# Halo buffer initialisation for the causal convolution in a fused Mamba and ternary-FFN kernel on raw Bass semaphores

A Trainium2 kernel in raw Bass, reviewed for correctness before it was run.

## The reference

~~~python
import numpy as np
import jax
import jax.numpy as jnp
def _softmax(x, axis=-1):
    return jax.nn.softmax(x, axis=axis)
def _gelu(x):
    return jax.nn.gelu(x, approximate=True)
def _silu(x):
    return jax.nn.silu(x)
def _sigmoid(x):
    return jax.nn.sigmoid(x)
def _layernorm(x, axis=-1, eps=1e-05):
    m = jnp.mean(x, axis=axis, keepdims=True)
    v = jnp.var(x, axis=axis, keepdims=True)
    return (x - m) / jnp.sqrt(v + eps)
def _scatter_add(tgt, idx, src, axis=0):
    return tgt.at[idx].add(src)
def _segment_sum(src, seg, n):
    return jax.ops.segment_sum(src, seg, n)
kernel_name = 'mk_seq_preln_d1_jaxref_r4_333e51'
def setup_inputs(seed: int=0):
    np.random.seed(seed)
    _w = jnp.asarray
    def _L0_attn_setup():
        import jax, jax.numpy as jnp
        import numpy as np
        D_MODEL, D_STATE, D_CONV, EXPAND, NHEADS, NGROUPS = (256, 16, 4, 2, 8, 1)
        D_INNER = D_MODEL * EXPAND
        HEADDIM = D_INNER // NHEADS
        D_XBC = D_INNER + 2 * NGROUPS * D_STATE
        D_IN_PROJ = 3 * D_INNER + D_XBC + NHEADS
        BATCH, SEQLEN = (2, 512)
        LN_EPS = 1e-05
        def _silu(x):
            return x * jax.nn.sigmoid(x)
        key = jax.random.key(seed)
        ks = jax.random.split(key, 8)
        u = jax.random.normal(ks[0], (BATCH, SEQLEN, D_MODEL), dtype=jnp.float32)
        W_in = jax.random.normal(ks[1], (D_IN_PROJ, D_MODEL), jnp.float32) / np.sqrt(D_MODEL)
        conv_w = jax.random.normal(ks[2], (D_XBC, 1, D_CONV), jnp.float32) / np.sqrt(D_CONV)
        conv_b = jnp.zeros((D_XBC,), jnp.float32)
        dt = jnp.exp(jax.random.uniform(ks[3], (NHEADS,)) * (np.log(0.1) - np.log(0.001)) + np.log(0.001))
        dt_bias = dt + jnp.log(-jnp.expm1(-dt))
        A_log = jnp.log(jax.random.uniform(ks[4], (NHEADS,), minval=0.9, maxval=0.999))
        D_param = jnp.ones((NHEADS,), jnp.float32)
        ln_gamma = jnp.ones((D_INNER,), jnp.float32)
        ln_beta = jnp.zeros((D_INNER,), jnp.float32)
        W_gate = jax.random.normal(ks[5], (D_INNER, D_INNER), jnp.float32) / np.sqrt(D_INNER)
        b_gate = jnp.zeros((D_INNER,), jnp.float32)
        W_out = jax.random.normal(ks[6], (D_MODEL, 2 * D_INNER), jnp.float32) / np.sqrt(2 * D_INNER)
        return dict(u=u, W_in=W_in, conv_w=conv_w, conv_b=conv_b, dt_bias=dt_bias, A_log=A_log, D_param=D_param, ln_gamma=ln_gamma, ln_beta=ln_beta, W_gate=W_gate, b_gate=b_gate, W_out=W_out)
    _L0_attn_in = _L0_attn_setup()
    def _L0_ffn_setup():
        import jax, jax.numpy as jnp
        import numpy as np
        EPS = 1e-06
        LN_EPS = 1e-05
        def _absmean_core(W):
            gamma = jnp.mean(jnp.abs(W)) + EPS
            Ws = W / gamma
            Wq = jnp.sign(Ws) * jnp.minimum(jnp.round(jnp.abs(Ws)), 1.0)
            return (Wq, gamma)
        @jax.custom_vjp
        def absmean(W):
            return _absmean_core(W)[0]
        def _absmean_fwd(W):
            Wq, gamma = _absmean_core(W)
            return (Wq, gamma)
        def _absmean_bwd(gamma, g):
            return (g / gamma,)
        absmean.defvjp(_absmean_fwd, _absmean_bwd)
        def layernorm(x, w, b, eps=LN_EPS):
            mu = jnp.mean(x, axis=-1, keepdims=True)
            var = jnp.mean((x - mu) ** 2, axis=-1, keepdims=True)
            return (x - mu) * jax.lax.rsqrt(var + eps) * w + b
        key = jax.random.key(seed)
        k1, k2, k3 = jax.random.split(key, 3)
        d, h = (256, 1024)
        B, T = (8, 512)
        return {'x': jax.random.normal(k1, (B, T, d), jnp.float32), 'W_fc': jax.random.normal(k2, (h, d), jnp.float32), 'ln_w': jnp.ones((h,), jnp.float32), 'ln_b': jnp.zeros((h,), jnp.float32), 'W_proj': jax.random.normal(k3, (d, h), jnp.float32)}
    _L0_ffn_in = _L0_ffn_setup()
    _d = {'L0_attn_u': _L0_attn_in['u'], 'L0_attn_W_in': _L0_attn_in['W_in'], 'L0_attn_conv_w': _L0_attn_in['conv_w'], 'L0_attn_conv_b': _L0_attn_in['conv_b'], 'L0_attn_dt_bias': _L0_attn_in['dt_bias'], 'L0_attn_A_log': _L0_attn_in['A_log'], 'L0_attn_D_param': _L0_attn_in['D_param'], 'L0_attn_ln_gamma': _L0_attn_in['ln_gamma'], 'L0_attn_ln_beta': _L0_attn_in['ln_beta'], 'L0_attn_W_gate': _L0_attn_in['W_gate'], 'L0_attn_b_gate': _L0_attn_in['b_gate'], 'L0_attn_W_out': _L0_attn_in['W_out'], 'L0_ffn_W_fc': _L0_ffn_in['W_fc'], 'L0_ffn_ln_w': _L0_ffn_in['ln_w'], 'L0_ffn_ln_b': _L0_ffn_in['ln_b'], 'L0_ffn_W_proj': _L0_ffn_in['W_proj']}
    _x0 = _d['L0_attn_u']
    _d['L0_attn_u'] = jax.random.normal(jax.random.fold_in(jax.random.key(seed), 1), (8, 1024, 256), dtype=_x0.dtype)
    del _x0
    return _d
def reference(L0_attn_u, L0_attn_W_in, L0_attn_conv_w, L0_attn_conv_b, L0_attn_dt_bias, L0_attn_A_log, L0_attn_D_param, L0_attn_ln_gamma, L0_attn_ln_beta, L0_attn_W_gate, L0_attn_b_gate, L0_attn_W_out, L0_ffn_W_fc, L0_ffn_ln_w, L0_ffn_ln_b, L0_ffn_W_proj):
    def _L0_attn_ref(u, W_in, conv_w, conv_b, dt_bias, A_log, D_param, ln_gamma, ln_beta, W_gate, b_gate, W_out):
        import jax, jax.numpy as jnp
        import numpy as np
        D_MODEL, D_STATE, D_CONV, EXPAND, NHEADS, NGROUPS = (256, 16, 4, 2, 8, 1)
        D_INNER = D_MODEL * EXPAND
        HEADDIM = D_INNER // NHEADS
        D_XBC = D_INNER + 2 * NGROUPS * D_STATE
        D_IN_PROJ = 3 * D_INNER + D_XBC + NHEADS
        BATCH, SEQLEN = (2, 512)
        LN_EPS = 1e-05
        def _silu(x):
            return x * jax.nn.sigmoid(x)
        B, L, _ = u.shape
        zxbcdt = u @ W_in.T
        z0 = zxbcdt[..., :D_INNER]
        x0 = zxbcdt[..., D_INNER:2 * D_INNER]
        xBC = zxbcdt[..., 3 * D_INNER:3 * D_INNER + D_XBC]
        dt = jax.nn.softplus(zxbcdt[..., -NHEADS:] + dt_bias)
        A = -jnp.exp(A_log)
        xBC_c = jnp.transpose(xBC, (0, 2, 1))
        xBC_c = jax.lax.conv_general_dilated(xBC_c, conv_w, window_strides=(1,), padding=[(D_CONV - 1, 0)], dimension_numbers=('NCH', 'OIH', 'NCH'), feature_group_count=D_XBC)
        xBC = _silu(jnp.transpose(xBC_c, (0, 2, 1)) + conv_b)
        x = xBC[..., :D_INNER].reshape(B, L, NHEADS, HEADDIM)
        Bm = xBC[..., D_INNER:D_INNER + D_STATE]
        Cm = xBC[..., D_INNER + D_STATE:]
        def step(h, inp):
            x_t, B_t, C_t, dt_t = inp
            dA = jnp.exp(dt_t * A)[:, :, None, None]
            h = dA * h + dt_t[:, :, None, None] * x_t[..., None] * B_t[:, None, None, :]
            y_t = jnp.einsum('bhpn,bn->bhp', h, C_t) + D_param[None, :, None] * x_t
            return (h, y_t)
        h0 = jnp.zeros((B, NHEADS, HEADDIM, D_STATE), u.dtype)
        xs = (jnp.moveaxis(x, 1, 0), jnp.moveaxis(Bm, 1, 0), jnp.moveaxis(Cm, 1, 0), jnp.moveaxis(dt, 1, 0))
        _, y = jax.lax.scan(step, h0, xs)
        y = jnp.moveaxis(y, 0, 1).reshape(B, L, D_INNER)
        mu = y.mean(-1, keepdims=True)
        var = ((y - mu) ** 2).mean(-1, keepdims=True)
        y = (y - mu) * jax.lax.rsqrt(var + LN_EPS) * ln_gamma + ln_beta
        gate = jax.nn.sigmoid(y @ W_gate.T + b_gate)
        y = gate * y
        mlp_skip = _silu(z0) * x0
        return jnp.concatenate([mlp_skip, y], axis=-1) @ W_out.T
    def _L0_ffn_ref(x, W_fc, ln_w, ln_b, W_proj):
        import jax, jax.numpy as jnp
        import numpy as np
        EPS = 1e-06
        LN_EPS = 1e-05
        def _absmean_core(W):
            gamma = jnp.mean(jnp.abs(W)) + EPS
            Ws = W / gamma
            Wq = jnp.sign(Ws) * jnp.minimum(jnp.round(jnp.abs(Ws)), 1.0)
            return (Wq, gamma)
        @jax.custom_vjp
        def absmean(W):
            return _absmean_core(W)[0]
        def _absmean_fwd(W):
            Wq, gamma = _absmean_core(W)
            return (Wq, gamma)
        def _absmean_bwd(gamma, g):
            return (g / gamma,)
        absmean.defvjp(_absmean_fwd, _absmean_bwd)
        def layernorm(x, w, b, eps=LN_EPS):
            mu = jnp.mean(x, axis=-1, keepdims=True)
            var = jnp.mean((x - mu) ** 2, axis=-1, keepdims=True)
            return (x - mu) * jax.lax.rsqrt(var + eps) * w + b
        h = jnp.einsum('btd,hd->bth', x, absmean(W_fc))
        h = jax.nn.gelu(h, approximate=False)
        h = layernorm(h, ln_w, ln_b)
        return jnp.einsum('bth,dh->btd', h, absmean(W_proj))
    x = L0_attn_u
    x = x + _L0_attn_ref(_layernorm(x, axis=-1), L0_attn_W_in, L0_attn_conv_w, L0_attn_conv_b, L0_attn_dt_bias, L0_attn_A_log, L0_attn_D_param, L0_attn_ln_gamma, L0_attn_ln_beta, L0_attn_W_gate, L0_attn_b_gate, L0_attn_W_out)
    x = x + _L0_ffn_ref(_layernorm(x, axis=-1), L0_ffn_W_fc, L0_ffn_ln_w, L0_ffn_ln_b, L0_ffn_W_proj)
    return x
_drawn_inputs = setup_inputs
def setup_inputs(seed=0):
    import zlib
    import numpy as np
    out = dict(_drawn_inputs(seed))
    spreads = {'L0_attn_conv_b': (0.0, 0.1),
     'L0_attn_D_param': (1.0, 0.2),
     'L0_attn_ln_gamma': (1.0, 0.2),
     'L0_attn_ln_beta': (0.0, 0.1),
     'L0_attn_b_gate': (0.0, 0.516),
     'L0_ffn_ln_w': (1.0, 0.2),
     'L0_ffn_ln_b': (0.0, 0.1)}
    factors = {'L0_attn_A_log': 8.0}
    for name, (base, spread) in spreads.items():
        noise = np.random.default_rng([zlib.crc32(name.encode()), seed]).standard_normal(out[name].shape)
        drawn = base * np.exp(spread * noise) if base else spread * noise
        out[name] = jnp.asarray(drawn.astype(out[name].dtype))
    for name, factor in factors.items():
        out[name] = (out[name] * factor).astype(out[name].dtype)
    return out
~~~

## The kernel before

This version read memory that it had not written, or went out of bounds:

~~~text
RuntimeError: Attempt to read data for sbuf tensor xbuf (id: 26) accessed memory that's partially uninitialized
~~~

~~~python
from contextlib import ExitStack
import numpy as np
import concourse.bass as bass
import concourse.mybir as mybir
from concourse.alu_op_type import AluOpType as ALU
P = 128
T = 512
NBLK = 16
NCH = 4
DM = 256
DI = 512
SW = 64.0
SMALL = {}
_at = 0
for _n, _w in (("dtb", 8), ("alog", 8), ("dcol", 4), ("lng", 4), ("lnb", 4), ("bg", 4), ("cw", 20), ("cb", 5),
               ("lnw", 8), ("lnbf", 8)):
    SMALL[_n] = (_at, _at + _w)
    _at += _w
NSMALL = _at
class Engine:
    def __init__(self, sem):
        self.sem = sem
        self.count = 0
        self.queue = []
        self.met = {}
    def wait(self, *tokens):
        for t in tokens:
            if t is None:
                continue
            if isinstance(t, list):
                self.wait(*t)
                continue
            sem, value = t
            if self.met.get(id(sem), 0) >= value:
                continue
            self.met[id(sem)] = value
            self.queue.append(lambda e, sem=sem, value=value: e.wait_ge(sem, value))
    def do(self, waits, name, *args, **kw):
        self.wait(*waits)
        self.count += 1
        sem = self.sem
        method = {
            "matmul": lambda e: e.matmul(*args, **kw), "transpose": lambda e: e.transpose(*args, **kw),
            "activation": lambda e: e.activation(*args, **kw),
            "tensor_tensor": lambda e: e.tensor_tensor(*args, **kw),
            "tensor_scalar": lambda e: e.tensor_scalar(*args, **kw),
            "scalar_tensor_tensor": lambda e: e.scalar_tensor_tensor(*args, **kw),
            "tensor_copy": lambda e: e.tensor_copy(*args, **kw), "memset": lambda e: e.memset(*args, **kw),
            "bn_stats": lambda e: e.bn_stats(*args, **kw), "bn_aggr": lambda e: e.bn_aggr(*args, **kw),
        }[name]
        self.queue.append(lambda e: method(e).then_inc(sem, 1))
        return (sem, self.count)
    def quiet(self, name, *args, **kw):
        if name == "matmul":
            self.queue.append(lambda e: e.matmul(*args, **kw))
        else:
            self.queue.append(lambda e: e.transpose(*args, **kw))
    def dma(self, waits, sem, value, out, in_):
        self.wait(*waits)
        self.queue.append(lambda e: e.dma_start(out, in_).then_inc(sem, 16))
        return (sem, value)
def build(nc, x_d, small_d, const_d, win_d, wg_d, wout_d, wfc_d, wpj_d, out_d):
    f32 = mybir.dt.float32
    f16 = mybir.dt.float16
    ACT = mybir.ActivationFunctionType
    ctx = ExitStack()
    with ctx:
        def sb(name, shape, dt=f32):
            return ctx.enter_context(nc.sbuf_tensor(name, shape, dt))
        def sem(name):
            return ctx.enter_context(nc.semaphore(name))
        PE, V, A, G, SP = (Engine(sem(n)) for n in ("s_pe", "s_dve", "s_act", "s_pool", "s_sp"))
        s_x = [sem(f"s_x{n}") for n in range(3)]
        s_o = [sem(f"s_o{n}") for n in range(2)]
        s_w = [sem(f"s_w{n}") for n in range(7)]
        small = sb("small", [P, NSMALL])
        const = sb("const", [P, 5 * P])
        ident, maskf, smask = const[:, 0:P], const[:, P:2 * P], const[:, 3 * P:4 * P]
        rep = const[0:16, 4 * P:5 * P]
        ul = sb("ul", [P, 2, P], f16)
        upto, after = ul[:, 0, :], ul[:, 1, :]
        def sm(n):
            return small[:, SMALL[n][0]:SMALL[n][1]]
        NIN = 1024 + 512 + 48 + 8
        XS0, BC0, DT0 = 1024, 1536, 1584
        win = sb("win", [P, 2, 2, NIN], f16)
        wg = sb("wg", [P, 2, 4, DI], f16)
        wout = sb("wout", [P, 2, 8, DM], f16)
        wfc = sb("wfc", [P, 2, 1024], f16)
        wpj = sb("wpj", [P, 8, DM], f16)
        r0 = sb("r0", [P, DM])
        aneg = sb("aneg", [P, 8])
        bgh = sb("bgh", [P, 4])
        cws = sb("cws", [P, 5, 4])
        gam = sb("gam", [P, 4])
        x = sb("x", [P, 3, NCH, DM])
        x2 = sb("x2", [P, 2, NCH, DM])
        xn = sb("xn", [P, NCH, DM])
        xnT = sb("xnT", [P, 2, 2, T], f16)
        x3T = sb("x3T", [P, 2, 2, T], f16)
        cat = sb("cat", [P, 2, 2, 4, T], f16)
        caty = sb("caty", [P, 2, 4, T], f16)
        xbuf = sb("xbuf", [P, 5, T + 3])
        cv = sb("cv", [P, 2, 5, T])
        ct = sb("ct", [16, T])
        sz = sb("sz", [P, 2, T])
        Xd = sb("Xd", [P, NCH, T])
        EM = sb("EM", [P, 8, P])
        rh = sb("rh", [P, 2, 8, P], f16)
        ec = sb("ec", [P, T])
        dec = sb("dec", [P, NCH])
        BE = sb("BE", [P, NCH, 8, 16])
        yT = sb("yT", [P, 4, T])
        yhl = sb("yhl", [P, 2, 4, T], f16)
        th = sb("th", [P, T])
        gy = th
        h = sb("h", [P, NCH, 1024])
        hT = sb("hT", [P, 2, 8, T], f16)
        st1 = sb("st1", [P, NCH, 6])
        mv1 = sb("mv1", [P, NCH, 2])
        rs1 = sb("rs1", [P, NCH])
        st3 = sb("st3", [P, NCH, 6])
        mv3 = sb("mv3", [P, NCH, 2])
        rs3 = sb("rs3", [P, NCH])
        sty = sb("sty", [P, NCH, 6])
        mvy = sb("mvy", [P, NCH, 2])
        rsy = sb("rsy", [P, NCH])
        sth = sb("sth", [P, NCH, 2, 6])
        mvh = sb("mvh", [P, NCH, 2])
        rsh = sb("rsh", [P, NCH])
        u = sb("u", [P, 2, NCH, 8])
        dtt = sb("dtt", [P, 6, NCH, 8])
        ahl = sb("ahl", [P, 2, NCH, 8], f16)
        arep = th[:, :].bitcast(f16).rearrange("p (q c e n) -> p q c e n", q=2, c=NCH, e=8)
        esuf = sb("esuf", [P, NCH, 8])
        Gm = sb("Gm", [P, 2, P])
        ones = Gm[:, 0, :]
        S = sb("S", [P, 3, P])
        banks = [ctx.enter_context(nc.psum_tensor(f"bank{n}", [P, T], f32)) for n in range(8)]
        free = [(b, None) for b in banks]
        def take():
            return free.pop(0)
        def give(bank, token):
            free.append((bank, token))
        dn = {}
        x_v = x_d.rearrange("b (i c p) d -> (b i) p c d", c=NCH, p=P)
        out_v = out_d.rearrange("b (i c p) d -> (b i) p c d", c=NCH, p=P)
        def load_x(i):
            return SP.dma([dn.get(("x_read", i - 3))], s_x[i % 3], 16 * (i // 3 + 1), x[:, i % 3, :, :], x_v[i])
        dn["x", 0] = load_x(0)
        tc = SP.dma([], s_w[0], 16, const[:, :], const_d)
        ts = SP.dma([], s_w[1], 16, small[:, :], small_d)
        wst = h[:, :, :].rearrange("p c f -> p (c f)")[:, 0:2 * NIN].rearrange("p (k n) -> p k n", k=2)
        for k in range(2):
            wsrc = win_d[k * P:(k + 1) * P, :]
            for n, (a, b, o) in enumerate(((0, 1024, 0), (1536, 2048, XS0), (2048, 2064, BC0), (2064, 2080, BC0 + 32),
                                           (2080, 2088, DT0))):
                tw = SP.dma([], s_w[2], 16 * (5 * k + n + 1), wst[:, k, o:o + b - a], wsrc[:, a:b])
        wgs, wos = yT[:, :, :], Xd[:, :, :].rearrange("p c t -> p (c t)").rearrange("p (k n) -> p k n", k=8)
        hTf = hT[:, :, :, :].rearrange("p a f t -> p (a f t)").bitcast(f32)
        wfs, wps = hTf[:, 0:2048], hTf[:, 2048:4096]
        twg = SP.dma([], s_w[3], 16, wgs, wg_d.rearrange("(k p) n -> p k n", p=P))
        two = SP.dma([], s_w[4], 16, wos, wout_d.rearrange("(k p) n -> p k n", p=P))
        twf = SP.dma([], s_w[5], 16, wfs.rearrange("p (k n) -> p k n", k=2), wfc_d.rearrange("(k p) n -> p k n", p=P))
        twp = SP.dma([], s_w[6], 16, wps.rearrange("p (k n) -> p k n", k=8), wpj_d.rearrange("(k p) n -> p k n", p=P))
        pad = V.do([], "memset", wst[:, :, BC0 + 16:BC0 + 32], 0.0)
        t_ones = V.do([], "memset", ones, 1.0)
        t_ul = V.do([tc], "tensor_copy", ul[:, :, :], const[:, P:3 * P].rearrange("p (a b) -> p a b", a=2))
        t_cw = V.do([ts], "tensor_scalar", cws[:, :, :], sm("cw").rearrange("p (j k) -> p j k", j=5), 1.0 / SW, None,
                    ALU.mult)
        t_bg = V.do([ts], "tensor_scalar", bgh[:, :], sm("bg"), 0.5, None, ALU.mult)
        a = A.do([tw, pad, ts, tc], "activation", win[:, 0, :, :], wst, ACT.Copy, scale=SW)
        t_win = V.do([a, tw], "scalar_tensor_tensor", win[:, 1, :, :].rearrange("p k n -> p (k n)"),
                     wst.rearrange("p k n -> p (k n)"), SW, win[:, 0, :, :].rearrange("p k n -> p (k n)"),
                     ALU.mult, ALU.subtract)
        dn["h_free"] = t_win
        a = A.do([ts], "activation", aneg[:, :], sm("alog"), ACT.Exp)
        t_an = V.do([a], "tensor_scalar", aneg[:, :], aneg[:, :], -1.0, None, ALU.mult)
        def prep_rest():
            a1 = A.do([twg], "activation", wg[:, 0, :, :], wgs, ACT.Copy, scale=SW)
            dn["wg"] = V.do([a1], "scalar_tensor_tensor", wg[:, 1, :, :].rearrange("p k n -> p (k n)"),
                            wgs.rearrange("p k n -> p (k n)"), SW, wg[:, 0, :, :].rearrange("p k n -> p (k n)"),
                            ALU.mult, ALU.subtract)
            for half, s in ((0, SW), (1, SW / 2)):
                k0 = 4 * half
                a1 = A.do([two], "activation", wout[:, 0, k0:k0 + 4, :], wos[:, k0:k0 + 4, :], ACT.Copy, scale=s)
                dn["wout"] = V.do([a1], "scalar_tensor_tensor",
                                  wout[:, 1, k0:k0 + 4, :].rearrange("p k n -> p (k n)"),
                                  wos[:, k0:k0 + 4, :].rearrange("p k n -> p (k n)"), s,
                                  wout[:, 0, k0:k0 + 4, :].rearrange("p k n -> p (k n)"), ALU.mult, ALU.subtract)
            yield 0
            habs = h[:, 0:2, :].rearrange("p c f -> p (c f)")
            hab2 = h[:, 2:4, :].rearrange("p c f -> p (c f)")
            a1 = A.do([twf, t_win], "activation", habs, wfs, ACT.Abs, accum_out=gam[:, 0:1])
            a2 = A.do([twp], "activation", hab2, wps, ACT.Abs, accum_out=gam[:, 1:2])
            b, f = take()
            m = PE.do([a1, a2, t_ones, f], "matmul", b[:, 0:2], ones, gam[:, 0:2], start=True, stop=True)
            dn["Gm_read", 0] = m
            v = V.do([m], "tensor_scalar", gam[:, 2:4], b[:, 0:2], 1.0 / 262144.0, 1e-6, ALU.mult, ALU.add)
            v = V.do([v], "tensor_scalar", gam[:, 2:4], gam[:, 2:4], 0.5, None, ALU.mult)
            v = V.do([v], "tensor_scalar", gam[:, 0:2], gam[:, 2:4], -1.0, None, ALU.mult)
            give(b, v)
            yield 0
            neg = h[:, 0:2, :].rearrange("p c f -> p (c f)")
            for n, (src, dst) in enumerate(((wfs, wfc[:, :, :].rearrange("p k n -> p (k n)")),
                                            (wps, wpj[:, :, :].rearrange("p k n -> p (k n)")))):
                below = V.do([v, a2], "tensor_scalar", neg, src, gam[:, n:n + 1], None, ALU.is_lt)
                v = V.do([below], "scalar_tensor_tensor", dst, src, gam[:, 2 + n:3 + n], neg, ALU.is_gt, ALU.subtract)
                yield 0
            dn["wq"] = v
            bhl = hT[:, :, 0:2, :].rearrange("p a f t -> p a (f t)").rearrange("p a (k m) -> p a k m", k=8)
            bsrc = sm("lnbf").unsqueeze(2).broadcast_to([P, 8, P])
            v1 = V.do([v], "tensor_copy", bhl[:, 0], bsrc)
            v2 = V.do([v1], "tensor_tensor", bhl[:, 1], bsrc, bhl[:, 0], ALU.subtract)
            b, f = take()
            PE.wait(v1, v2, f)
            for k in range(8):
                for part in range(2):
                    m = PE.do([], "matmul", b[:, 0:DM], bhl[:, part, k, :], wpj[:, k, :],
                              start=(k == 0 and part == 0), stop=(k == 7 and part == 1))
            dn["r0"] = V.do([m], "tensor_copy", r0[:, :], b[:, 0:DM])
            give(b, dn["r0"])
            dn["hT_read"] = m
            dn["h_free"] = v
            yield 0
        mhalf = sb("mhalf", [P, NCH])
        t_mh = V.do([], "memset", mhalf[:, :], -0.5)
        def rsqrt(waits, dst, var):
            v = V.do(waits, "tensor_scalar", dst, var, 1e-5, None, ALU.add)
            return G.do([v, t_mh], "tensor_tensor", dst, dst, mhalf[:, 0:dst.shape[1]], ALU.pow)
        def ln_T(src, src_t, st, mv, rs, dst, key, i):
            for c in range(NCH):
                b1 = V.do([src_t], "bn_stats", st[:, c, :], src[:, c, :])
            for c in range(NCH):
                b2 = V.do([b1], "bn_aggr", mv[:, c, :], st[:, c, :])
            r = rsqrt([b2], rs[:, :], mv[:, :, 1])
            yield 0
            n = [V.do([r, dn.get("xn_read")], "tensor_scalar", xn[:, c, :], src[:, c, :], mv[:, c, 0:1],
                      rs[:, c:c + 1], ALU.subtract, ALU.mult) for c in range(NCH)]
            dn[key, "norm", i] = n[-1]
            for k in range(2):
                b, f = take()
                PE.wait(f, tc)
                for c in range(NCH):
                    m = PE.do([n[c]], "transpose", b[:, c * P:(c + 1) * P], xn[:, c, k * P:(k + 1) * P], ident)
                a = A.do([m, dn.get((key, "read", i - 1))], "activation", dst[:, 0, k, :], b[:, :], ACT.Copy)
                v = V.do([a], "tensor_tensor", dst[:, 1, k, :], b[:, :], dst[:, 0, k, :], ALU.subtract)
                give(b, v)
                if k == 1:
                    dn["xn_read"] = m
                yield 0.44
            dn[key, i] = v
        def three(b_ap, lhs, rhs, waits, ks):
            PE.wait(*waits)
            seq = [(k, q) for k in ks for q in ((0, 0), (0, 1), (1, 0))]
            for n, (k, (p, q)) in enumerate(seq):
                if n + 1 < len(seq):
                    PE.quiet("matmul", b_ap, lhs(p, k), rhs(q, k), start=(n == 0), stop=False)
                else:
                    m = PE.do([], "matmul", b_ap, lhs(p, k), rhs(q, k), start=False, stop=True)
            return m
        def gen_a(i):
            if i + 1 < NBLK:
                dn["x", i + 1] = load_x(i + 1)
            yield from ln_T(x[:, i % 3], dn["x", i], st1, mv1, rs1, xnT, "xnT", i)
            ready = dn["xnT", i]
            def fm(col, width, b):
                return three(b[0:width, :], lambda p, k: win[:, p, k, col:col + width], lambda q, k: xnT[:, q, k, :],
                             [ready, t_win, free_t], range(2))
            b, free_t = take()
            for c in range(NCH):
                m = three(b[:, 8 * c:8 * c + 8], lambda p, k: xnT[:, p, k, c * P:(c + 1) * P],
                          lambda q, k: win[:, q, k, DT0:DT0 + 8], [ready, t_win, free_t], range(2))
            dn["u", i] = V.do([m, dn.get(("u_read", i - 2))], "scalar_tensor_tensor", u[:, i % 2, :, :],
                              b[:, 0:32].rearrange("p (c e) -> p c e", c=NCH), 1.0 / SW,
                              sm("dtb").unsqueeze(1).broadcast_to([P, NCH, 8]), ALU.mult, ALU.add)
            give(b, dn["u", i])
            yield 0.7
            if i % 2 == 0:
                halo = V.do([dn.get("halo_src")], "memset", xbuf[:, :, 0:3], 0.0)
            else:
                halo = V.do([dn["halo_src"]], "tensor_copy", xbuf[:, :, 0:3], xbuf[:, :, T:T + 3])
            cs = cv[:, i % 2]
            cfree = dn.get(("cv_read", i - 2))
            for j in (4, 0, 1, 2, 3):
                w = 48 if j == 4 else P
                b, free_t = take()
                m = fm(BC0 if j == 4 else XS0 + j * P, w, b)
                a1 = A.do([m, halo], "activation", xbuf[0:w, j, 3:T + 3], b[0:w, :], ACT.Copy)
                a2 = A.do([cfree, t_cw], "activation", cs[0:w, j, :], b[0:w, :], ACT.Identity,
                          scale=cws[0:w, j, 3:4], bias=sm("cb")[0:w, j:j + 1])
                give(b, a2)
                v = a2
                for k in (2, 1, 0):
                    v = V.do([a1, v], "scalar_tensor_tensor", cs[0:w, j, :], xbuf[0:w, j, k:k + T],
                             cws[0:w, j, k:k + 1], cs[0:w, j, :], ALU.mult, ALU.add)
                if j == 4:
                    dn["conv4", i] = v
                yield 1.3
            dn["halo_src"] = v
            A.wait(dn["conv4", i])
            A.do([], "activation", cs[0:16, 4, :], cs[0:16, 4, :], ACT.Silu)
            for g in range(2):
                dn["xs", i] = A.do([v], "activation", cs[:, 2 * g:2 * g + 2, :], cs[:, 2 * g:2 * g + 2, :], ACT.Silu)
            yield 0
            for j in range(4):
                b, free_t = take()
                m = fm(j * P, P, b)
                a = A.do([m, dn.get(("sz_read", j % 2))], "activation", sz[:, j % 2, :], b[:, :], ACT.Silu, scale=1.0 / SW)
                give(b, a)
                yield 1.3
                b, free_t = take()
                m = fm(DI + j * P, P, b)
                v = V.do([m, a], "scalar_tensor_tensor", sz[:, j % 2, :], b[:, :], 1.0 / SW, sz[:, j % 2, :],
                         ALU.mult, ALU.mult)
                give(b, v)
                a = A.do([v, dn.get(("cat_read", i - 2))], "activation", cat[:, i % 2, 0, j, :], sz[:, j % 2, :], ACT.Copy)
                dn["sz_read", j % 2] = G.do([a, dn.get(("cat_read", i - 2))], "tensor_tensor", cat[:, i % 2, 1, j, :], sz[:, j % 2, :], cat[:, i % 2, 0, j, :],
                                     ALU.subtract)
                yield 1.3
            dn["xnT", "read", i] = m
            dn["cat", i] = dn["sz_read", 1]
        def gen_b(i):
            cs = cv[:, i % 2]
            ui = u[:, i % 2]
            e_, w_, l_, dt, a_, d_ = (dtt[:, n] for n in range(6))
            v0 = V.do([dn["u", i], dn.get("dt_read")], "scalar_tensor_tensor", e_, ui, -1.0, ui, ALU.mult, ALU.min)
            t_ct = A.do([dn["conv4", i], dn.get("ct_read")], "activation", ct[:, :], cs[32:48, 4, :], ACT.Silu)
            A.queue.append(lambda e: e.preload_act_table_set("natural_log_exp_and_others"))
            a0 = A.do([v0], "activation", e_, e_, ACT.Exp)
            v1 = V.do([a0], "tensor_scalar", w_, e_, 1.0, None, ALU.add)
            v2 = V.do([v1], "scalar_tensor_tensor", d_, w_, 1.0, e_, ALU.subtract, ALU.subtract)
            a1 = A.do([v1], "activation", l_, w_, ACT.Ln)
            v3 = V.do([a1], "scalar_tensor_tensor", dt, ui, 0.0, l_, ALU.max, ALU.add)
            dn["u_read", i] = v3
            t_dt = V.do([v3, v2], "tensor_tensor", dt, dt, d_, ALU.subtract)
            v4 = V.do([t_dt, t_an], "tensor_tensor", a_, dt, aneg[:, :].unsqueeze(1).broadcast_to([P, NCH, 8]),
                      ALU.mult)
            v5 = V.do([v4, dn.get("ahl_read")], "tensor_copy", ahl[:, 0], a_)
            t_a = V.do([v5], "tensor_tensor", ahl[:, 1], a_, ahl[:, 0], ALU.subtract)
            v6 = V.do([t_a, dn.get("gy_read")], "tensor_copy", arep[:, 0], ahl[:, 0].unsqueeze(3).broadcast_to([P, NCH, 8, 16]))
            v7 = V.do([], "tensor_copy", arep[:, 1], ahl[:, 1].unsqueeze(3).broadcast_to([P, NCH, 8, 16]))
            def seg(c):
                for q in range(2):
                    t = G.do([t_a, dn.get("rh_read"), t_ul], "tensor_tensor", rh[:, q],
                             ahl[:, q, c, :].unsqueeze(2).broadcast_to([P, 8, P]),
                             upto.unsqueeze(1).broadcast_to([P, 8, P]), ALU.mult)
                dn["rh", i, c] = t
            seg(0)
            yield 0
            b, f = take()
            PE.wait(v7, f, t_ul)
            for c in range(NCH):
                for q in range(2):
                    m = PE.do([], "matmul", b[:, c * P:(c + 1) * P], arep[:, q, c, :, :], upto,
                              start=(q == 0), stop=(q == 1))
            t_ec = A.do([m, dn.get("ec_read")], "activation", ec[:, :], b[:, :], ACT.Exp)
            give(b, t_ec)
            b, f = take()
            PE.wait(f)
            for q in range(2):
                m = PE.do([t_a], "matmul", b[:, 0:32], after, ahl[:, q].rearrange("p c e -> p (c e)"),
                          start=(q == 0), stop=(q == 1))
            t_es = A.do([m, dn.get("esuf_read")], "activation", esuf[:, :, :].rearrange("p c e -> p (c e)"),
                        b[:, 0:32], ACT.Exp)
            give(b, t_es)
            yield 0.5
            for j in range(4):
                t_xd = A.do([dn["xs", i], dn.get("yT_read")], "activation", yT[:, j, :], cs[:, j, :], ACT.Copy,
                            scale=sm("dcol")[:, j:j + 1])
            b, f = take()
            m = PE.do([t_ct, dn["xs", i], f], "matmul", b[:, :], rep, ct[:, :], start=True, stop=True)
            t_dc = V.do([t_ec], "tensor_copy", dec[:, :], ec[:, :].rearrange("p (c t) -> p c t", c=NCH)[:, :, P - 1])
            t_ce = V.do([m, t_dc], "tensor_tensor", ec[:, :], b[:, :], ec[:, :], ALU.mult)
            give(b, t_ce)
            b, f = take()
            PE.wait(f)
            for c in range(NCH):
                m = PE.do([], "transpose", b[:, 16 * c:16 * c + 16], cs[0:16, 4, c * P:(c + 1) * P],
                          ident[0:16, 0:16])
            t_be = V.do([m, t_es, dn.get("BE_read")], "tensor_tensor", BE[:, :, :, :],
                        b[:, 0:64].rearrange("p (c n) -> p c n", c=NCH).unsqueeze(2).broadcast_to([P, NCH, 8, 16]),
                        esuf[:, :, :].unsqueeze(3).broadcast_to([P, NCH, 8, 16]), ALU.mult)
            dn["esuf_read"] = t_be
            give(b, t_be)
            yield 1.2
            bu, fu = take()
            PE.wait(fu)
            for c in range(NCH):
                cc = slice(c * P, (c + 1) * P)
                first = i % 2 == 0 and c == 0
                b, f = take()
                m = PE.do([f], "matmul", b[:, 0:P], cs[0:16, 4, cc], ct[:, cc], start=True, stop=True)
                t_g = V.do([m, dn.get(("Gm_read", c % 2))], "tensor_tensor", Gm[:, c % 2, :], b[:, 0:P], maskf,
                           ALU.mult)
                give(b, t_g)
                b, f = take()
                PE.wait(f)
                for j in range(4):
                    m = PE.do([], "transpose", b[:, j * P:(j + 1) * P], cs[:, j, cc], ident)
                t_X = V.do([m, t_dt, dn.get("Xd_read"), dn.get("wout")], "tensor_tensor",
                           Xd[:, c, :].rearrange("p (e q) -> p e q", e=8), b[:, :].rearrange("p (e q) -> p e q", e=8),
                           dt[:, c, :].unsqueeze(2).broadcast_to([P, 8, 64]), ALU.mult)
                give(b, t_X)
                yield 0.7
                for half in range(2):
                    b, f = take()
                    PE.wait(f, dn["rh", i, c])
                    for q in range(2):
                        m = PE.do([], "matmul", b[:, :], after,
                                  rh[:, q, 4 * half:4 * half + 4, :].rearrange("p e t -> p (e t)"),
                                  start=(q == 0), stop=(q == 1))
                    t_E = A.do([m, dn.get("EM_read")], "activation",
                               EM[:, 4 * half:4 * half + 4, :].rearrange("p e t -> p (e t)"), b[:, :], ACT.Exp)
                    give(b, t_E)
                dn["rh_read"] = m
                if c + 1 < NCH:
                    seg(c + 1)
                else:
                    dn["ahl_read"] = dn["rh", i, c]
                t_M = V.do([t_E, t_g], "tensor_tensor", EM[:, :, :], EM[:, :, :],
                           Gm[:, c % 2, :].unsqueeze(1).broadcast_to([P, 8, P]), ALU.mult)
                dn["Gm_read", c % 2] = t_M
                yield 0.9
                for j in range(4):
                    m = PE.do([t_X, t_be], "matmul", bu[32 * j:32 * j + 32, cc],
                              BE[:, c, 2 * j:2 * j + 2, :].rearrange("p e n -> p (e n)"), Xd[:, c, j * P:(j + 1) * P],
                              start=True, stop=True)
                so, sn = dn.get("slot", 0), (dn.get("slot", 0) + 1) % 3
                dn["slot"] = sn
                if first:
                    v = V.do([m, dn.get(("S_read", sn)), tc], "tensor_tensor", S[:, sn, :], bu[:, cc], smask, ALU.mult)
                else:
                    v = V.do([m, dn.get(("S_read", sn)), dn["S"], t_ce], "scalar_tensor_tensor", S[:, sn, :],
                             S[:, so, :], dec[:, c:c + 1], bu[:, cc], ALU.mult, ALU.add)
                    v = V.do([v], "tensor_tensor", S[:, sn, :], S[:, sn, :], smask, ALU.mult)
                s_old = dn.get("S")
                dn["S"] = v
                if c == NCH - 1:
                    give(bu, v)
                    dn["BE_read"] = m
                yield 0.3
                b, f = take()
                PE.wait(f, t_M, t_ce)
                for j in range(4):
                    for e in range(2):
                        m = PE.do([], "matmul", b[64 * e:64 * e + 64, j * P:(j + 1) * P],
                                  Xd[:, c, j * P + 64 * e:j * P + 64 * e + 64], EM[:, 2 * j + e, :],
                                  start=True, stop=first, skip_group_check=True)
                    if not first:
                        m = PE.do([s_old], "matmul", b[:, j * P:(j + 1) * P], S[32 * j:32 * j + 32, so, :],
                                  ec[32 * j:32 * j + 32, cc], start=False, stop=True, skip_group_check=True)
                dn["EM_read"] = m
                dn["S_read", so] = m
                t_y = V.do([m, t_xd], "tensor_tensor", yT[:, :, cc], yT[:, :, cc],
                           b[:, :].rearrange("p (j t) -> p j t", j=4), ALU.add)
                give(b, t_y)
                yield 1.4
                b, f = take()
                PE.wait(f)
                for j in range(4):
                    mt = PE.do([t_y], "transpose", b[:, j * P:(j + 1) * P], yT[:, j, cc], ident)
                v = V.do([mt], "bn_stats", sty[:, c, :], b[:, :])
                v = V.do([v], "bn_aggr", mvy[:, c, :], sty[:, c, :])
                v = rsqrt([v], rsy[:, c:c + 1], mvy[:, c, 1:2])
                t_n = V.do([v], "tensor_scalar", Xd[:, c, :], b[:, :], mvy[:, c, 0:1], rsy[:, c:c + 1],
                           ALU.subtract, ALU.mult)
                give(b, t_n)
                yield 0.45
            dn["ec_read"] = m
            dn["cv_read", i] = [m, t_xd]
            dn["ct_read"] = m
            dn["dt_read"] = t_X
            for j in range(4):
                b, f = take()
                PE.wait(f, t_n)
                for c in range(NCH):
                    m = PE.do([], "transpose", b[:, c * P:(c + 1) * P], Xd[:, c, j * P:(j + 1) * P], ident)
                a = A.do([m, mt], "activation", yT[:, j, :], b[:, :], ACT.Identity, scale=sm("lng")[:, j:j + 1],
                         bias=sm("lnb")[:, j:j + 1])
                give(b, a)
                a = A.do([a, dn.get("yhl_read")], "activation", yhl[:, 0, j, :], yT[:, j, :], ACT.Copy)
                t_yl = G.do([a, dn.get("yhl_read")], "tensor_tensor", yhl[:, 1, j, :], yT[:, j, :], yhl[:, 0, j, :], ALU.subtract)
                yield 0.45
            dn["Xd_read"] = m
            for g in range(4):
                b, f = take()
                m = three(b[:, :], lambda p, k: wg[:, p, k, g * P:(g + 1) * P], lambda q, k: yhl[:, q, k, :],
                          [f, t_yl, dn["wg"]], range(4))
                a = A.do([m, dn.get("gy_read"), t_bg], "activation", th[:, :], b[:, :], ACT.Tanh, scale=0.5 / SW,
                         bias=bgh[:, g:g + 1])
                give(b, a)
                v = V.do([a, t_yl], "scalar_tensor_tensor", gy[:, :], th[:, :], 1.0, yT[:, g, :],
                         ALU.add, ALU.mult)
                a = A.do([v, dn.get("caty_read")], "activation", caty[:, 0, g, :], gy[:, :], ACT.Copy)
                t_gl = G.do([a, dn.get("caty_read")], "tensor_tensor", caty[:, 1, g, :], gy[:, :], caty[:, 0, g, :], ALU.subtract)
                dn["gy_read"] = t_gl
                yield 2.6
            dn["yT_read"] = [v, t_yl]
            dn["yhl_read"] = m
            for g in range(2):
                b, f = take()
                for c in (2 * g, 2 * g + 1):
                    def lhs(p, k):
                        t = cat[:, i % 2, p, k, :] if k < 4 else caty[:, p, k - 4, :]
                        return t[:, c * P:(c + 1) * P]
                    m = three(b[:, (c % 2) * DM:(c % 2 + 1) * DM], lhs, lambda q, k: wout[:, q, k, :],
                              [f, t_gl, dn["cat", i], dn["wout"]], range(8))
                    yield 2.6
                v = V.do([m, dn["x", i], dn.get(("x2_read", i - 2))], "scalar_tensor_tensor",
                         x2[:, i % 2, 2 * g:2 * g + 2, :].rearrange("p c d -> p (c d)"), b[:, :], 1.0 / SW,
                         x[:, i % 3, 2 * g:2 * g + 2, :].rearrange("p c d -> p (c d)"), ALU.mult, ALU.add)
                give(b, v)
            dn["cat_read", i] = m
            dn["caty_read"] = m
            dn["x_read", i] = v
            dn["x2", i] = v
            yield 0
        def gen_c(i):
            xi = x2[:, i % 2]
            yield from ln_T(xi, dn["x2", i], st3, mv3, rs3, x3T, "x3T", i)
            t_r = [G.do([dn["x3T", "norm", i], dn["r0"]], "tensor_tensor", xi[:, 2 * g:2 * g + 2, :],
                        xi[:, 2 * g:2 * g + 2, :], r0[:, :].unsqueeze(1).broadcast_to([P, 2, DM]), ALU.add)
                   for g in range(2)]
            t_h = []
            for c in range(NCH):
                for n in range(2):
                    b, f = take()
                    PE.wait(f, dn["x3T", i], dn["wq"])
                    for k in range(2):
                        for p in range(2):
                            m = PE.do([], "matmul", b[:, :], x3T[:, p, k, c * P:(c + 1) * P],
                                      wfc[:, k, n * T:(n + 1) * T], start=(k == 0 and p == 0), stop=(k == 1 and p == 1))
                    a = A.do([m, dn["h_free"]], "activation", h[:, c, n * T:(n + 1) * T], b[:, :], ACT.Gelu)
                    give(b, a)
                    v = V.do([a], "bn_stats", sth[:, c, n, :], h[:, c, n * T:(n + 1) * T])
                    yield 0.9
                v = V.do([v], "bn_aggr", mvh[:, c, :], sth[:, c, :, :].rearrange("p n s -> p (n s)"))
                v = rsqrt([v], rsh[:, c:c + 1], mvh[:, c, 1:2])
                t_h.append(V.do([v], "tensor_scalar", h[:, c, :], h[:, c, :], mvh[:, c, 0:1], rsh[:, c:c + 1],
                                ALU.subtract, ALU.mult))
            dn["x3T", "read", i] = m
            for k in range(8):
                b, f = take()
                PE.wait(f)
                for c in range(NCH):
                    m = PE.do([t_h[c]], "transpose", b[:, c * P:(c + 1) * P], h[:, c, k * P:(k + 1) * P], ident)
                a = A.do([m, dn["hT_read"]], "activation", hT[:, 0, k, :], b[:, :], ACT.Copy,
                         scale=sm("lnw")[:, k:k + 1])
                v = V.do([a], "scalar_tensor_tensor", hT[:, 1, k, :], b[:, :], sm("lnw")[:, k:k + 1], hT[:, 0, k, :],
                         ALU.mult, ALU.subtract)
                give(b, v)
                yield 0.45
            dn["h_free"] = m
            for g in range(2):
                b, f = take()
                PE.wait(f, v)
                for c in (2 * g, 2 * g + 1):
                    for k in range(8):
                        for p in range(2):
                            m = PE.do([], "matmul", b[:, (c % 2) * DM:(c % 2 + 1) * DM],
                                      hT[:, p, k, c * P:(c + 1) * P], wpj[:, k, :], start=(k == 0 and p == 0),
                                      stop=(k == 7 and p == 1))
                    yield 1.75
                vo = V.do([m, t_r[g]], "tensor_tensor", xi[:, 2 * g:2 * g + 2, :].rearrange("p c d -> p (c d)"),
                          b[:, :], xi[:, 2 * g:2 * g + 2, :].rearrange("p c d -> p (c d)"), ALU.add)
                give(b, vo)
            dn["hT_read"] = m
            dn["x2_read", i] = SP.dma([vo], s_o[i % 2], 16 * (i // 2 + 1), out_v[i], xi)
            yield 0
        def run(gens):
            live = [[0.0, total, g] for total, g in gens]
            while live:
                at = min(live, key=lambda s: s[0] / s[1])
                try:
                    at[0] += next(at[2]) + 0.05
                except StopIteration:
                    live.remove(at)
        run([(20.0, gen_a(0)), (1.0, prep_rest())])
        for i in range(NBLK + 1):
            gens = []
            if i < NBLK:
                gens.append((40.0, gen_b(i)))
            if i + 1 < NBLK:
                gens.append((20.0, gen_a(i + 1)))
            if i >= 1:
                gens.append((18.0, gen_c(i - 1)))
            run(gens)
        SP.wait(dn["x2_read", NBLK - 2], dn["x2_read", NBLK - 1])
        block = ctx.enter_context(nc.Block())
        @block.sync
        def _(eng):
            for q in SP.queue:
                q(eng)
        @block.gpsimd
        def _(eng):
            for q in G.queue:
                q(eng)
        @block.scalar
        def _(eng):
            for q in A.queue:
                q(eng)
        @block.vector
        def _(eng):
            for q in V.queue:
                q(eng)
        @block.tensor
        def _(eng):
            for q in PE.queue:
                q(eng)
def kernel(**inputs):
    import concourse.bacc as bacc
    from concourse.bass_utils import run_bass_kernel_spmd
    g = {n: np.asarray(v) for n, v in inputs.items()}
    f = np.float32
    def cols(v, k):
        return np.ascontiguousarray(v.reshape(k, P).T)
    def spread(v):
        return np.broadcast_to(v, (P, v.shape[0]))
    cw = np.zeros((P, 5, 4), f)
    cb = np.zeros((P, 5), f)
    w, bias = g["L0_attn_conv_w"][:, 0, :], g["L0_attn_conv_b"]
    for j in range(4):
        cw[:, j, :] = w[j * P:(j + 1) * P]
        cb[:, j] = bias[j * P:(j + 1) * P]
    cw[0:16, 4], cw[32:48, 4] = w[512:528], w[528:544]
    cb[0:16, 4], cb[32:48, 4] = bias[512:528], bias[528:544]
    small = np.concatenate([
        spread(g["L0_attn_dt_bias"]), spread(g["L0_attn_A_log"]), cols(np.repeat(g["L0_attn_D_param"], 64), 4),
        cols(g["L0_attn_ln_gamma"], 4), cols(g["L0_attn_ln_beta"], 4), cols(g["L0_attn_b_gate"], 4),
        cw.reshape(P, 20), cb, cols(g["L0_ffn_ln_w"], 8), cols(g["L0_ffn_ln_b"], 8)], axis=1)
    r = np.arange(P)
    const = np.concatenate([
        np.eye(P, dtype=f), (r[:, None] <= r[None, :]).astype(f), (r[:, None] > r[None, :]).astype(f),
        ((r[:, None] // 16) % 2 == r[None, :] // 64).astype(f), (r[:, None] == r[None, :] % 16).astype(f)], axis=1)
    arrays = {
        "x": g["L0_attn_u"], "small": np.ascontiguousarray(small), "consts": const,
        "win": np.ascontiguousarray(g["L0_attn_W_in"].T), "wg": np.ascontiguousarray(g["L0_attn_W_gate"].T),
        "wout": np.ascontiguousarray(g["L0_attn_W_out"].T), "wfc": np.ascontiguousarray(g["L0_ffn_W_fc"].T),
        "wpj": np.ascontiguousarray(g["L0_ffn_W_proj"].T),
    }
    nc = bacc.Bacc("TRN2", target_bir_lowering=False, num_devices=1)
    args = [nc.dram_tensor("in_" + n, v.shape, mybir.dt.from_np(v.dtype), kind="ExternalInput").ap()
            for n, v in arrays.items()]
    out = nc.dram_tensor("out_y", (8, 1024, DM), mybir.dt.float32, kind="ExternalOutput").ap()
    build(nc, *args, out)
    res = run_bass_kernel_spmd(nc, [{"in_" + n: v for n, v in arrays.items()}], core_ids=[0])
    return res.results[0]["out_y"]
~~~

## The change

The simulator refused the odd-block halo copy because row 4 of `xbuf` holds only 48 live partitions, while the copy moves all 128. The change clears the whole of that row once at the start on the Vector engine. It stores the token as the first `halo_src`, so the first halo write and every later one follow the clear. The rest of the pipeline, three interleaved generators per block with hand-counted semaphores, stays as it was.

~~~diff
--- before.py
+++ after.py
@@ -142,8 +142,9 @@
             return free.pop(0)
         def give(bank, token):
             free.append((bank, token))
         dn = {}
+        dn["halo_src"] = V.do([], "memset", xbuf[:, 4, :], 0.0)
         x_v = x_d.rearrange("b (i c p) d -> (b i) p c d", c=NCH, p=P)
         out_v = out_d.rearrange("b (i c p) d -> (b i) p c d", c=NCH, p=P)
         def load_x(i):
             return SP.dma([dn.get(("x_read", i - 3))], s_x[i % 3], 16 * (i // 3 + 1), x[:, i % 3, :, :], x_v[i])
~~~

## The check

The check is the build for the chip, then a run in the instruction-level simulator with its race detector on. The run must end, and the outputs must be finite and agree with the reference within bounds. The ways it can end:

A. it passes
B. a data race: two accesses to the same memory (SBUF, PSUM or DRAM) that nothing orders, a PSUM bank conflict among them
C. a semaphore race: a wait that different increments can meet, or an increment or clear that is not ordered with a wait and can change what the wait sees
D. deadlock or hang: instructions wait on each other for ever, whether the build finds the cycle, the simulator stops, or the run times out
E. NaN or inf turns up in an output or on the way
F. wrong values: finite, but they differ from the reference by more than the check allows
G. a read of memory that was never written or still holds another tile's data, or an access out of bounds
H. the build refuses the kernel: no space, an operand or instruction that the hardware rules do not allow, or a check of the builder such as low-precision accumulation
I. the chip stops the program with an error

## The review, before the run

**Changed code.** `xbuf[:, 4, :]` is cleared by V. The first halo memset waits for that token. `a1` waits for `halo`, so ACT writes `xbuf[0:w, j, 3:T + 3]` only afterwards. For j=4, w is 48, so partitions 48–127 keep zeros and the odd-block copy of `T:T + 3` reads written bytes. Rows 0–3 are written on all 128 partitions in block 0. The old failure is closed.

That failure stopped the run in `gen_a(1)`, which is issued in round 0. Rounds 1 to 16, the first to include `gen_c`, are therefore unproven.

**Deadlock and counts.** Every wait names a token already emitted, and each engine queue follows emission order, so no cycle can form. `s_w[2]` gets ten DMAs and is waited only at 160. `s_x` and `s_o` never have two DMAs in flight on one semaphore.

**PSUM.**
- Each bank's release token covers the last read, and ACT and DVE reads of one bank are chained (`V.do([a], ...)`).
- `bu` is held across four chunks. The next chunk's PE write follows the `yT` transposes, which wait for `t_y`, and `t_y` follows the `S` read on V.
- In the y bank, each `start=True` clears bits only for column groups that are already finished.

**Other shared buffers.**
- `arep`/`th` is guarded by `gy_read`; `Xd` by `Xd_read` and `wout`.
- `yT` is guarded by `yT_read`, and the `wgs` alias is finished before `gen_b(0)`.
- `cv`, `ct`, `ec`, `EM`, `rh`, `S`, `cat`, `caty`, `h`, `hT` and `x2` each have a read token that covers the last reader.
- `pad` covers the gap columns of `win`.

**Least trusted place: `xn`.** There is one `xn` buffer, and `ln_T` is run by both `gen_a` and `gen_c`. The norm writes `xn` after waiting for `dn.get("xn_read")`. That token is replaced only at `if k == 1`, while the generator already yields after k=0.

Tracing `run` in round 1, with b total 40, a total 20 and c total 18:
1. b yields 0: 0.05/40 = 0.00125.
2. a does its statistics and yields 0: 0.0025.
3. c does its statistics and yields 0: 0.00278.
4. b is lowest and yields 0.5: 0.60/40 = 0.015.
5. a normalises into `xn`, transposes k=0 and yields 0.44: 0.54/20 = 0.027.
6. c is lowest at 0.00278. It reads the old `xn_read`, normalises `x2` into the same `xn`, and transposes k=0.
7. b is lowest at 0.015 and runs.
8. a resumes at 0.027 and transposes `xn[:, c, k * P:(k + 1) * P]` for k=1. The buffer now holds c's rows.

Features 128–255 of `xnT` for block i+1 therefore come from the FFN layernorm of block i−1. All three generators are live in rounds 1 to 14, so blocks 2 to 15 are affected. Blocks 0 and 1 stay clean.

**Does the race detector see it?** Probably not.
- c's norm follows, in V's queue, the V subtract that waited for ACT, which waited for a's k=0 transposes. That write-after-read is ordered.
- a's k=1 transposes follow, in PE's queue, c's k=0 transposes, which waited for all four of c's norm tokens. That read is ordered too.
- `xn_read` then advances to the later PE token, so the next round is guarded.

The accesses are fully ordered and carry the wrong data.

**Effect.** Half the input features of `win` are wrong for 14 of 16 blocks. This corrupts z0, x0, the convolution and dt, then the state, the gate and the residual. The values are normalised data, so nothing overflows: f16 weights at ×64 stay near 20, and decay exponents are non-positive. The error is of the order of the signal, and the ternary FFN enlarges it. No tolerance would hide that.

**Numerics otherwise.** The hi/lo f16 splits, softplus with correction, ternary threshold, SW scaling and the SW/2 scale for the doubled gate all agree with the reference.

Chances: A 3%, B 6%, C 1%, D 1%, E 1%, F 84%, G 3%, H 1%, I 0%.

Forecast: F

## The result

The version failed with a data race.

~~~text
PsumBankConflict: PSUM bank conflict (core 0): PE WRITE(bank7) and the earlier PE WRITE(bank7) both use PSUM bank 7, partitions 0-31, and nothing orders them: the earlier instruction is PE instruction #227 and engine PE is only synchronized with PE instructions through #220. PSUM collision: two Tensor Engine matmuls from different row tiles (stationary operands at SBUF partitions 0 and 32, tiling mode 32x128) write the same PSUM bank quadrant (partitions 0-127 and 0-127) without ordering. The PE array runs different row tiles of one tiling mode concurrently; on trn2 this is NRT error 1004 (PSUM_COLLISION) at 4 or more fp32 columns per matmul and silently wrong sums at 1-2 columns. Order the two with a semaphore wait, or put them on different banks. (neuron-cc's scheduler fences such pairs, in a pass concourse does not run; Tile serializes the accesses to each PSUM bank.)
Prior Instruction I-7939 :  PE Matmult out=[dt.float32@bank7_set:[[512, 128], [1, 128]]] in=[dt.float32@ec_set+128:[[512, 32], [1, 128]], dt.float32@S_set+128:[[384, 32], [1, 128]]] start_tensor_calc=False stop_tensor_calc=True tile_size=(32, 128) tile_position=(0, 0)  update:S[s_pe]++1
Current Instruction I-7942 :  PE Matmult out=[dt.float32@bank7_set+128:[[512, 128], [1, 128]]] in=[dt.float32@ec_set+16512:[[512, 32], [1, 128]], dt.float32@S_set+12416:[[384, 32], [1, 128]]] start_tensor_calc=False stop_tensor_calc=True tile_size=(32, 128) tile_position=(32, 0)  update:S[s_pe]++1
~~~

## The repair

A later version passed the same check. Against the failing version:

~~~diff
--- before.py
+++ after.py
@@ -247,10 +247,9 @@
                 a = A.do([m, dn.get((key, "read", i - 1))], "activation", dst[:, 0, k, :], b[:, :], ACT.Copy)
                 v = V.do([a], "tensor_tensor", dst[:, 1, k, :], b[:, :], dst[:, 0, k, :], ALU.subtract)
                 give(b, v)
-                if k == 1:
-                    dn["xn_read"] = m
-                yield 0.44
+            dn["xn_read"] = m
             dn[key, i] = v
+            yield 0.88
         def three(b_ap, lhs, rhs, waits, ks):
             PE.wait(*waits)
             seq = [(k, q) for k in ks for q in ((0, 0), (0, 1), (1, 0))]
@@ -443,13 +442,14 @@
                 yield 0.3
                 b, f = take()
                 PE.wait(f, t_M, t_ce)
+                off = None
                 for j in range(4):
                     for e in range(2):
                         m = PE.do([], "matmul", b[64 * e:64 * e + 64, j * P:(j + 1) * P],
                                   Xd[:, c, j * P + 64 * e:j * P + 64 * e + 64], EM[:, 2 * j + e, :],
                                   start=True, stop=first, skip_group_check=True)
                     if not first:
-                        m = PE.do([s_old], "matmul", b[:, j * P:(j + 1) * P], S[32 * j:32 * j + 32, so, :],
+                        m = off = PE.do([s_old, off], "matmul", b[:, j * P:(j + 1) * P], S[32 * j:32 * j + 32, so, :],
                                   ec[32 * j:32 * j + 32, cc], start=False, stop=True, skip_group_check=True)
                 dn["EM_read"] = m
                 dn["S_read", so] = m
~~~

## Which parts matter

Each of these was run through the same check:

- only the part of the repair at lines 250 to 254 (from `if k == 1:`) of the failing version: failed with a data race, as before
- only the part of the repair at lines 446 to 446 (from `for j in range(4):`) of the failing version: failed with a data race, as before
- the repair without its part at lines 250 to 254 (from `if k == 1:`) of the failing version: gave wrong values ("output 0 (8, 1024, 256): relative error 6.112e-01 (under 2e-2 is asked for); farthest at (2, 391, 2): -38.9503059387207 for 60.15302658081055")
- the repair without its part at lines 452 to 452 (from `m = PE.do([s_old], "matmul", b[:, j * P:(j + 1) * P], S[32 * j:32 * j `) of the failing version: failed with a data race, as before

## Why

**The fault.** It lies in the output matmuls of `gen_b`, which the change to `xbuf` does not touch. For each `j`, two matmuls write `b[64 * e:64 * e + 64, j * P:(j + 1) * P]` with a 128-row contraction. Then, if the chunk is not `first`, a third adds the old state:

`m = PE.do([s_old], "matmul", b[:, j * P:(j + 1) * P], S[32 * j:32 * j + 32, so, :],`

Its stationary operand covers 32 partitions starting at `32 * j`, so each `j` uses a different 32-row tile of the array. All four write all 128 partitions of the same bank. The only token in its wait list is `s_old`, a Vector token. Nothing makes the matmul for `j` wait for the one for `j - 1`.

**Reading the message.**
- The earlier write is at `bank7_set`, tile (0, 0), so j=0. The later one is at `bank7_set+128`, tile (32, 0), so j=1.
- `ec_set+128` and `ec_set+16512` (32·512 + 128) give c=1.
- `S_set+128` and `S_set+12416` (32·384 + 128) give `so` = 1.
- In block 0, chunk 0 has `so` = 0 and writes slot 1, so chunk 1 has `so` = 1. Chunk 1 of block 0 is also the first chunk with `first` false. The offsets also fit later blocks.
- I-7939 and I-7942 leave room for exactly the two 128-row matmuls of j=1 between them.

Disjoint columns do not help, because the checker's rule goes by bank and quadrant. Issue order on one engine does not help either, because the message treats row tiles of one tiling mode as concurrent. The pattern repeats in 64 − 8 = 56 chunks.

**The repair.** `off` carries the token of the previous state matmul, and `PE.do([s_old, off], ...)` waits for it. This makes PE wait on its own semaphore, so the second write follows completion of the first. That is the semaphore wait the message asks for, so it orders the accesses and does not merely hide them. `off = None` alone was run and failed as before. It only gives the name a value for j=0. The repair without the line that waits on `off` also failed as before. That wait is therefore what removes the race.

**A second fault.** The part at lines 250 to 254 has nothing to do with the race: alone, it failed as before. It is still needed. The repair without it gave relative error 6.112e-01. `xn` is shared by `gen_a` and `gen_c`, and `ln_T` yielded between its two transposed halves while `dn["xn_read"]` was not yet updated. The other generator could then overwrite `xn` before the k=1 transposes. The repair publishes the token after both halves and, once the norm has written `xn`, yields only afterwards. The race ended the run first and hid this fault.

**The change under review.** The memset of `xbuf[:, 4, :]` is sound: it stays in the version that passes.

**Not settled.** Putting the four state matmuls on separate banks, the other way out that the message offers, is not run. The runs do not show which blocks were wrong. The worst element (2, 391, 2) lies in block 4.

## On a chip

The Trainium skill's PSUM page reports that two Tensor Engine writes from different row tiles of one tiling mode into one bank and quadrant raise error 1004 at four or more fp32 columns, and these write 128 columns. Here two full-height matmuls stand between the pair, and nothing shown says whether that keeps the two apart on silicon. The `xn` fault would give wrong values on a chip too, because it follows from the program order in the code.

## The review in hindsight

The review forecast F. The fault it found in `xn` is real: the repair without that part gave wrong values and no race, as its trace and its ordering argument said. It missed the fault that comes first.

The gap is at "In the y bank, each `start=True` clears bits only for column groups that are already finished." That sentence is right about the accumulation bits of that bank, but the review did not go on to ask which row tiles the matmuls use. `S[32 * j:32 * j + 32, so, :]` beside an output of `b[:, j * P:(j + 1) * P]` shows four row tiles writing one bank on all partitions, and the wait list `[s_old]` holds no PE token. The PSUM page's rule on row tiles then points to the conflict.

A second step fell short: "Rounds 1 to 16, the first to include `gen_c`, are therefore unproven" leaves round 0 as if covered. The review's own yield arithmetic, applied to round 0, has b at 3.90/40 = 0.0975 after the state update of chunk 0 and a at 1.78/20 = 0.089. So a emits the halo copy before b reaches chunk 1. The chunk-1 output matmuls wait for `t_M`, which comes after that copy in the Vector queue, so the earlier failing run had never reached them.

## What to carry to other kernels

When matmuls of one tiling mode take stationary operands from different 32-partition offsets and write one PSUM bank and quadrant, check that a wait or an explicit drain orders each after the previous one's completion or that they go to different banks. Disjoint columns and a shared engine queue do not satisfy the checker. After a change that only lets a run go further, review everything behind the old stopping point, the rest of the same round included. A scratch buffer shared by interleaved generators needs its last read emitted and that read's token published before any yield that lets another generator write it; here, with the accesses fully ordered, the fault showed as wrong values, not as a race.
